# A change to a kernel

A Trainium2 kernel in Tile for eight cores. Each change is traced through the code before it is run; then its result is given, and at the end why.

## The inputs

From the reference program:

~~~python
kernel_name = 'mk_xattn_ffn_d1_seqx_r8_830582'
~~~

The reference program's inputs, by name, type and shape, before any split over the cores:

~~~text
x: bfloat16 [128, 64, 128]
ctx_1024: bfloat16 [128, 64, 128]
L0_xattn_Wq: bfloat16 [128, 128]
L0_xattn_bq: bfloat16 [128]
L0_xattn_Wk: bfloat16 [128, 128]
L0_xattn_bk: bfloat16 [128]
L0_xattn_Wv: bfloat16 [128, 128]
L0_xattn_bv: bfloat16 [128]
L0_xattn_Wo: bfloat16 [128, 128]
L0_xattn_bo: bfloat16 [128]
L0_ffn_weight: bfloat16 [128, 128]
L0_ffn_bias: bfloat16 [128]
L0_ffn_so_conv_w: bfloat16 [32, 4]
L0_ffn_so_conv_b: bfloat16 [32]
L0_ffn_so_gamma: bfloat16 [32]
L0_ffn_so_beta: bfloat16 [32]
L0_ffn_so_lin_w: bfloat16 [128, 32]
L0_ffn_so_lin_b: bfloat16 [128]
L0_ffn_si_conv_w: bfloat16 [32, 4]
L0_ffn_si_conv_b: bfloat16 [32]
L0_ffn_si_gamma: bfloat16 [32]
L0_ffn_si_beta: bfloat16 [32]
L0_ffn_si_lin_w: bfloat16 [128, 32]
L0_ffn_si_lin_b: bfloat16 [128]
~~~

## The kernel

This version passes the check below.

~~~python
import ml_dtypes
import numpy as np
from concourse import mybir
F32 = mybir.dt.float32
BF16 = mybir.dt.bfloat16
ACTF = mybir.ActivationFunctionType
ALU = mybir.AluOpType
AX = mybir.AxisListType
EPS = 1e-5
NEG = -3.0e38
def input_shard_spec():
    return {
        "x": (("core_a", "core_b", "hbm"), None, None),
        "ctx_1024": (("core_a", "core_b", "hbm"), None, None),
    }
def _const_bf16():
    ident = np.eye(128, dtype=np.float32)
    ones_row = np.zeros((128, 128), np.float32)
    ones_row[0] = 1.0
    return np.concatenate([ident, ones_row], axis=1).astype(ml_dtypes.bfloat16)
def _const_f32():
    d = np.arange(128)
    mq = ((d[:, None] // 8) % 4 == np.arange(4)[None, :]).astype(np.float32)
    mb = (d[:, None] // 64 == np.arange(2)[None, :]).astype(np.float32)
    mbr = ((d[:, None] // 32) % 2 == np.arange(2)[None, :]).astype(np.float32)
    m4 = (d[:, None] // 4 == np.arange(32)[None, :]).astype(np.float32)
    return np.concatenate([mq, mb, mbr, m4], axis=1)
def _const_late():
    d = np.arange(128)
    fold = (d[:, None] % 64 == d[None, :] % 64).astype(np.float32) / 16.0
    ident = np.eye(128, dtype=np.float32)
    one = np.ones((128, 128), np.float32)
    epsr = np.tile(np.array([[0.0, EPS / 8.0]], np.float32), (128, 8))
    return np.concatenate([fold, ident, one, epsr], axis=1)
def kernel(tc, ins, outs):
    nc = tc.nc
    x, ctx, out = ins["x"], ins["ctx_1024"], outs[0]
    groups = [list(range(8))]
    d_cb = nc.inline_tensor(_const_bf16(), name="d_cb")
    d_cf = nc.inline_tensor(_const_f32(), name="d_cf")
    d_cl = nc.inline_tensor(_const_late(), name="d_cl")
    PE = nc.tensor
    isq = 1.0 / float(np.sqrt(np.float32(8.0)))
    def row(n):
        return ins[n].rearrange("(o d) -> o d", o=1)
    with (
        tc.sbuf_pool(name="w", bufs=1) as wp,
        tc.sbuf_pool(name="big", bufs=1) as bp,
        tc.sbuf_pool(name="work", bufs=3) as kp,
        tc.psum_pool(name="ps", bufs=2) as pp,
    ):
        x_sb = bp.tile([128, 4, 2, 128], BF16, name="x_sb")
        c_sb = bp.tile([128, 8, 128], BF16, name="c_sb")
        cb = wp.tile([128, 256], BF16, name="cb")
        cf = wp.tile([128, 40], F32, name="cf")
        cl = wp.tile([128, 400], F32, name="cl")
        wq = [wp.tile([128, 128], BF16, name="w_" + n) for n in "qkvo"]
        wff = wp.tile([128, 128], BF16, name="wff")
        lin = wp.tile([128, 2, 2, 32], BF16, name="lin")
        rowsA = wp.tile([3, 128], BF16, name="rowsA")
        rowsB = wp.tile([4, 128], BF16, name="rowsB")
        lrow = wp.tile([1, 512], BF16, name="lrow")
        every = wp.tile([128, 8, 2], F32, name="every")
        gath = bp.tile([128, 4, 8, 256], BF16, name="gath")
        xv = x.rearrange("(G b) (p tt) d -> G (b p) tt d", G=4, tt=2).rearrange("G p tt d -> p G tt d")
        cv = ctx.rearrange("(T b) k d -> T (b k) d", b=2).rearrange("T p d -> p T d")
        nc.scalar.dma_start(out=cb[:], in_=d_cb[:, :])
        nc.sync.dma_start(out=x_sb[:, 0:2, :, :], in_=xv[:, 0:2, :, :])
        nc.sync.dma_start(out=x_sb[:, 2:4, :, :], in_=xv[:, 2:4, :, :])
        nc.scalar.dma_start(out=c_sb[:, 0:4, :], in_=cv[:, 0:4, :])
        nc.sync.dma_start(out=wq[1][:], in_=ins["L0_xattn_Wk"][:, :])
        nc.sync.dma_start(out=wq[0][:], in_=ins["L0_xattn_Wq"][:, :])
        nc.sync.dma_start(out=cf[:], in_=d_cf[:, :])
        nc.sync.dma_start(out=wq[2][:], in_=ins["L0_xattn_Wv"][:, :])
        g = nc.gpsimd
        for i, n in enumerate(["bq", "bk", "bv"]):
            g.dma_start(out=rowsA[i : i + 1, :], in_=row("L0_xattn_" + n))
        nc.sync.dma_start(out=c_sb[:, 4:8, :], in_=cv[:, 4:8, :])
        nc.sync.dma_start(out=wq[3][:], in_=ins["L0_xattn_Wo"][:, :])
        for i, n in enumerate(["so", "si"]):
            g.dma_start(out=rowsB[0:1, i * 32 : i * 32 + 32], in_=row(f"L0_ffn_{n}_gamma"))
            g.dma_start(out=rowsB[1:2, i * 32 : i * 32 + 32], in_=row(f"L0_ffn_{n}_beta"))
            g.dma_start(out=rowsB[2 + i : 3 + i, :], in_=ins[f"L0_ffn_{n}_conv_w"].rearrange("(o g) f -> o (g f)", o=1))
        nc.sync.dma_start(out=lrow[:, 384:512], in_=row("L0_xattn_bo"))
        nc.sync.dma_start(out=cl[:], in_=d_cl[:, :])
        nc.sync.dma_start(out=wff[:], in_=ins["L0_ffn_weight"][:, :])
        for i, n in enumerate(["so", "si"]):
            nc.sync.dma_start(out=lin[:, 0, i, :], in_=ins[f"L0_ffn_{n}_lin_w"][:, :])
            nc.sync.dma_start(out=lrow[:, i * 128 : i * 128 + 128], in_=row(f"L0_ffn_{n}_lin_b"))
        nc.sync.dma_start(out=lrow[:, 256:384], in_=row("L0_ffn_bias"))
        ident, ones1 = cb[:, 0:128], cb[0:1, 128:256]
        c_mq, c_mb, c_mbr, c_m4 = cf[:, 0:4], cf[:, 4:6], cf[:, 6:8], cf[:, 8:40]
        c_fold, c_idf, c_one1, c_eps = cl[:, 0:128], cl[:, 128:256], cl[0:1, 256:384], cl[0:1, 384:400]
        ET = mybir.EngineType
        with (
            tc.collective(replica_groups=groups, shared_outs=[every[:], gath[:]], sems=5) as cc,
            tc.manual_schedule(engines={ET.PE, ET.DVE, ET.Activation, ET.Pool}),
        ):
            V, A, P = nc.vector, nc.scalar, nc.gpsimd
            A.preload_act_table(ACTF.Sqrt)
            warm = wp.tile([128, 128], BF16, name="warm")
            V.memset(warm[:], 0.0)
            wm_ps = pp.tile([128, 128], F32, name="wm_ps", tag="av")
            def spin(n):
                for _ in range(n):
                    PE.matmul(wm_ps[:], warm[:], warm[:], start=True, stop=True)
            spin(26)
            epsc = wp.tile([128, 1], F32, name="epsc")
            V.memset(epsc[:], EPS)
            half = wp.tile([128, 4], F32, name="half")
            V.memset(half[:], -0.5)
            st1 = bp.tile([128, 8, 6], F32, name="st1")
            mv1 = bp.tile([128, 8, 2], F32, name="mv1")
            rs1 = bp.tile([128, 8], F32, name="rs1")
            ve1 = bp.tile([128, 4], F32, name="ve1")
            xn1 = bp.tile([128, 8, 128], BF16, name="xn1")
            x8 = x_sb[:].rearrange("p a b d -> p (a b) d")
            wT = wp.tile([128, 4, 128], BF16, name="wT")
            ctxT = bp.tile([128, 8, 128], BF16, name="ctxT")
            kT = bp.tile([128, 1024], BF16, name="kT")
            vall = bp.tile([128, 8, 16, 2, 9], BF16, name="vall")
            xnT = bp.tile([128, 8, 128], BF16, name="xnT")
            qT = bp.tile([128, 1024], BF16, name="qT")
            qbd = bp.tile([128, 4, 1024], BF16, name="qbd")
            colsA = wp.tile([128, 3], F32, name="colsA")
            def stats1(r):
                for i in r:
                    V.bn_stats(st1[:, i, :], x8[:, i, :])
            def aggr1(r):
                for i in r:
                    V.bn_aggr(mv1[:, i, :], st1[:, i, :])
            def apply1(r):
                for i in r:
                    V.tensor_scalar(xn1[:, i, :], x8[:, i, :], mv1[:, i, 0:1], rs1[:, i : i + 1], ALU.subtract, ALU.mult)
            def wtr(i):
                t = pp.tile([128, 128], BF16, name="wT_ps", tag="mm")
                PE.transpose(t[:], wq[i][:], ident)
                return lambda: A.copy(wT[:, i, :], t[:])
            def ctx_tr(hf):
                t = pp.tile([128, 4, 128], BF16, name="t_ps", tag="sc", bufs=3)
                for i in range(4):
                    PE.transpose(t[:, i, :], c_sb[:, hf * 4 + i, :], ident)
                d = ctxT[:, hf * 4 : hf * 4 + 4, :]
                return (lambda: A.copy(d, t[:])) if hf == 0 else (lambda: V.tensor_copy(d, t[:]))
            def x_tr(hf):
                t = pp.tile([128, 4, 128], BF16, name="xt_ps", tag="mm")
                for i in range(4):
                    PE.transpose(t[:, i, :], xn1[:, hf * 4 + i, :], ident)
                return lambda: V.tensor_copy(xnT[:, hf * 4 : hf * 4 + 4, :], t[:])
            def k_proj(hf):
                t = pp.tile([128, 512], F32, name="k_ps", tag="sc", bufs=3)
                PE.matmul(t[:], wT[:, 1, :], ctxT[:, hf * 4 : hf * 4 + 4, :], start=True, stop=True)
                return lambda: A.activation(kT[:, hf * 512 : hf * 512 + 512], t[:], ACTF.Identity, bias=colsA[:, 1:2])
            def v_proj(hf):
                t = pp.tile([128, 4, 128], F32, name="v_ps", tag="mm")
                for i in range(4):
                    PE.matmul(t[:, i, :], ctxT[:, hf * 4 + i, :], wT[:, 2, :], start=True, stop=True)
                src = t[:].rearrange("p t (h e) -> p t h e", e=8)
                d = vall[:, hf * 4 : hf * 4 + 4, :, :, :]
                return (
                    lambda: A.activation(d[:, :, :, 0, 0:8], src, ACTF.Copy, scale=c_mb[:, 0:1]),
                    lambda: V.tensor_scalar(d[:, :, :, 1, 0:8], src, c_mb[:, 1:2], None, ALU.mult),
                )
            def q_proj(G, n):
                t = pp.tile([128, 256 * n], F32, name="q_ps", tag="sc", bufs=3)
                for i in range(n):
                    PE.matmul(
                        t[:, i * 256 : i * 256 + 256], wT[:, 0, :],
                        xnT[:, (G + i) * 2 : (G + i) * 2 + 2, :].rearrange("d t p -> d p t"), start=True, stop=True)
                cs = slice(G * 256, (G + n) * 256)
                def ev():
                    if G == 0:
                        V.tensor_scalar(qT[:, cs], t[:], colsA[:, 0:1], None, ALU.add)
                    else:
                        A.activation(qT[:, cs], t[:], ACTF.Identity, bias=colsA[:, 0:1])
                def mask():
                    for j in range(4):
                        V.tensor_scalar(qbd[:, j, cs], qT[:, cs], c_mq[:, j : j + 1], None, ALU.mult)
                return ev, mask
            oT = bp.tile([128, 4, 256], BF16, name="oT")
            xb = bp.tile([128, 4, 2, 128], F32, name="xb")
            x1 = bp.tile([128, 4, 2, 128], F32, name="x1")
            fx = bp.tile([128, 4, 2, 2, 128], BF16, name="fx")
            xn2T = bp.tile([128, 4, 2, 128], BF16, name="xn2T")
            xc_ps = pp.tile([128, 512], F32, name="xc_ps", tag="xc", bufs=1)
            bst = bp.tile([128, 2, 6], F32, name="bst")
            cmat = wp.tile([128, 2, 32], BF16, name="cmat")
            S = {}
            def scores(G, pair):
                for gq in pair:
                    S["sc", G, gq] = pp.tile([128, 512], F32, name="sc", tag="sc", bufs=3)
                for T2 in range(2):
                    for gq in pair:
                        for b2 in range(2):
                            c0 = G * 256 + T2 * 128 + b2 * 64
                            pr = slice(gq * 32, gq * 32 + 32)
                            PE.matmul(
                                S["sc", G, gq][b2 * 64 : b2 * 64 + 64, T2 * 256 : T2 * 256 + 256],
                                kT[pr, c0 : c0 + 64], qbd[pr, :, c0 : c0 + 64],
                                start=True, stop=True, tile_position=(gq * 32, b2 * 64))
            def ex(G, gq):
                pt = kp.tile([128, 2, 4, 64], BF16, name="pt", tag="pt", bufs=6)
                A.activation(pt[:].rearrange("p b c d -> p (b c d)"), S["sc", G, gq][:], ACTF.Exp, scale=isq)
                S["pt", G, gq] = pt
            def avmm(G, pair):
                if pair == QA:
                    S["av", G] = pp.tile([128, 2, 2, 8, 9], F32, name="av", tag="av")
                for T2 in range(2):
                    for j in range(4):
                        for gq in pair:
                            h2, hp = gq // 2, (gq % 2) * 4 + j
                            PE.matmul(
                                S["av", G][h2 * 64 : h2 * 64 + 64, T2, :, hp, :], S["pt", G, gq][:, T2, j, :],
                                vall[:, G * 2 + T2, gq * 4 + j, :, :], start=True, stop=True,
                                tile_position=(0, h2 * 64))
            QA, QB = (0, 2), (1, 3)
            def norm_o(G):
                rl = kp.tile([128, 32], F32, name="rl", tag="rl")
                o = kp.tile([128, 2, 2, 8, 8], BF16, name="o", tag="o")
                avv = S["av", G][:].rearrange("p a b c e -> p (a b c) e")
                V.reciprocal(rl[:], avv[:, :, 8])
                V.tensor_tensor(
                    o[:].rearrange("p a b c e -> p (a b c) e"), avv[:, :, 0:8],
                    rl[:].unsqueeze(2).broadcast_to([128, 32, 8]), ALU.mult)
                S["o", G] = o
            def otr(G):
                oT_ps = pp.tile([128, 256], F32, name="oT_ps", tag="mm")
                for T2 in range(2):
                    for b2 in range(2):
                        for h2 in range(2):
                            c0 = T2 * 128 + b2 * 64
                            PE.matmul(
                                oT_ps[h2 * 64 : h2 * 64 + 64, c0 : c0 + 64],
                                S["o", G][:, T2, b2, :, :].rearrange("p a b -> p (a b)"),
                                ident[:, h2 * 64 : h2 * 64 + 64], start=True, stop=True, tile_position=(0, h2 * 64))
                return lambda: A.copy(oT[:, G, :], oT_ps[:])
            def wo(G):
                t = pp.tile([128, 2, 128], F32, name="wo_ps", tag="mm")
                for tt in range(2):
                    PE.matmul(
                        t[:, tt, :], oT[:, G, :].rearrange("p (a b) -> p a b", b=2)[:, :, tt], wT[:, 3, :],
                        start=True, stop=True)
                return lambda: V.tensor_tensor(x1[:, G, :, :], t[:], xb[:, G, :, :], ALU.add)
            def ln2a(G):
                st = kp.tile([128, 2, 6], F32, name="st2", tag="st2")
                mv = kp.tile([128, 2, 2], F32, name="mv2", tag="mv2")
                ve = kp.tile([128, 2], F32, name="ve2", tag="ve2")
                rs = kp.tile([128, 2], F32, name="rs2", tag="rs2")
                for i in range(2):
                    V.bn_stats(st[:, i, :], x1[:, G, i, :])
                for i in range(2):
                    V.bn_aggr(mv[:, i, :], st[:, i, :])
                V.tensor_scalar(ve[:], mv[:, :, 1], EPS, None, ALU.add)
                P.tensor_tensor(rs[:], ve[:], half[:, 0:2], ALU.pow)
                S["ln2", G] = mv, rs
            def ln2b(G):
                mv, rs = S["ln2", G]
                for i in range(2):
                    V.tensor_scalar(
                        fx[:, G, i, 1, :], x1[:, G, i, :], mv[:, i, 0:1], rs[:, i : i + 1], ALU.subtract, ALU.mult)
            def x2tr(G):
                t = pp.tile([128, 2, 128], BF16, name="x2t_ps", tag="mm")
                for tt in range(2):
                    PE.transpose(t[:, tt, :], fx[:, G, tt, 1, :], ident)
                return lambda: A.copy(xn2T[:, G, :, :], t[:])
            def conv(G):
                hf = G // 2
                hs = slice(hf * 64, hf * 64 + 64)
                cs = slice((G % 2) * 256, (G % 2) * 256 + 256)
                PE.matmul(
                    xc_ps[hs, cs], cmat[:].rearrange("p a b -> p (a b)"),
                    xn2T[:, G, :, :].rearrange("p a b -> p (a b)"), start=True, stop=True, tile_position=(0, hf * 64))
                return lambda: V.bn_stats(bst[hs, G % 2, :], xc_ps[hs, cs])
            stats1(range(0, 4))
            aggr1(range(0, 4))
            A.activation(rs1[:, 0:4], mv1[:, 0:4, 1], ACTF.Sqrt, bias=epsc[:])
            ev_c0 = ctx_tr(0)
            ev_c0()
            stats1(range(4, 6))
            V.reciprocal(rs1[:, 0:4], rs1[:, 0:4])
            e1 = wtr(1)
            e1()
            e0 = wtr(0)
            e0()
            spin(6)
            apply1(range(0, 4))
            ca_ps = pp.tile([128, 3], BF16, name="ca_ps", tag="mm")
            PE.transpose(ca_ps[:], rowsA[:], ident[0:3, 0:3])
            V.tensor_copy(colsA[:], ca_ps[:])
            ev_k0 = k_proj(0)
            ev_k0()
            A.preload_act_table(ACTF.Exp)
            ev_x0 = x_tr(0)
            ev_x0()
            spin(4)
            ev_q0, mask0 = q_proj(0, 1)
            ev_q1, mask1 = q_proj(1, 1)
            stats1(range(6, 8))
            aggr1(range(4, 8))
            V.tensor_scalar(ve1[:], mv1[:, 4:8, 1], EPS, None, ALU.add)
            P.tensor_tensor(rs1[:, 4:8], ve1[:], half[:], ALU.pow)
            for b2 in range(2):
                P.tensor_copy(
                    vall[:, :, :, b2, 8].rearrange("p a b -> p (a b)"), c_mb[:, b2 : b2 + 1].broadcast_to([128, 128]))
            ev_q0()
            e2 = wtr(2)
            e2()
            mask0()
            spin(6)
            va, vb = v_proj(0)
            va()
            scores(0, QA)
            ex(0, 0)
            vb()
            ev_q1()
            scores(0, (1,))
            ex(0, 2)
            mask1()
            ex(0, 1)
            scores(0, (3,))
            apply1(range(4, 8))
            e3 = wtr(3)
            ex(0, 3)
            e3()
            avmm(0, QA)
            ev_x1 = x_tr(1)
            ev_x1()
            scores(1, QA)
            ex(1, 0)
            ev_c1 = ctx_tr(1)
            ev_c1()
            avmm(0, QB)
            norm_o(0)
            ev_q2, mask2 = q_proj(2, 2)
            ex(1, 2)
            ev_q2()
            ot0 = otr(0)
            ot0()
            bvb = wp.tile([128, 128], BF16, name="bvb")
            V.tensor_copy(bvb[:], colsA[:, 2:3].broadcast_to([128, 128]))
            mask2()
            bo_ps = pp.tile([128, 128], F32, name="bo_ps", tag="mm")
            PE.matmul(bo_ps[:], ones1, lrow[:, 384:512], start=True, stop=False)
            PE.matmul(bo_ps[:], bvb[:], wT[:, 3, :], start=False, stop=True)
            bo2 = wp.tile([128, 128], F32, name="bo2")
            V.tensor_copy(bo2[:], bo_ps[:])
            for G in range(4):
                P.tensor_tensor(
                    xb[:, G, :, :], x_sb[:, G, :, :], bo2[:].unsqueeze(1).broadcast_to([128, 2, 128]), ALU.add)
            scores(1, QB)
            ev_k1 = k_proj(1)
            ex(1, 1)
            ev_k1()
            ex(1, 3)
            avmm(1, QA)
            va, vb = v_proj(1)
            va()
            vb()
            scores(2, QA)
            x1f = wo(0)
            x1f()
            ln2a(0)
            ex(2, 0)
            avmm(1, QB)
            norm_o(1)
            ex(2, 2)
            V.tensor_copy(rowsB[0:2, 64:128], rowsB[0:2, 0:64])
            cb_ps = pp.tile([128, 4], BF16, name="cb_ps", tag="mm")
            PE.transpose(cb_ps[:], rowsB[:], ident[0:4, 0:4])
            colsB = wp.tile([128, 4], F32, name="colsB")
            V.tensor_copy(colsB[:], cb_ps[:])
            for br in range(2):
                V.tensor_scalar(cmat[:, br, :], c_m4, colsB[:, 2 + br : 3 + br], None, ALU.mult)
            scores(2, QB)
            ot1 = otr(1)
            ex(2, 1)
            ot1()
            ln2b(0)
            ex(2, 3)
            x1f = wo(1)
            avmm(2, QA)
            x2e = x2tr(0)
            x2e()
            x1f()
            ln2a(1)
            scores(3, QA)
            ex(3, 0)
            cv0 = conv(0)
            avmm(2, QB)
            cv0()
            norm_o(2)
            ex(3, 2)
            scores(3, QB)
            ot2 = otr(2)
            ln2b(1)
            ex(3, 1)
            ot2()
            ex(3, 3)
            x1f = wo(2)
            avmm(3, QA)
            x2e = x2tr(1)
            x2e()
            x1f()
            ln2a(2)
            cv1 = conv(1)
            avmm(3, QB)
            cv1()
            norm_o(3)
            ot3 = otr(3)
            ot3()
            ln2b(2)
            x1f = wo(3)
            x2e = x2tr(2)
            x2e()
            x1f()
            ln2a(3)
            cv2 = conv(2)
            cv2()
            ln2b(3)
            x2e = x2tr(3)
            x2e()
            cv3 = conv(3)
            cv3()
            bmv = kp.tile([128, 2], F32, name="bmv", tag="bmv")
            V.bn_aggr(bmv[:], bst[:].rearrange("p a b -> p (a b)"))
            pay = wp.tile([128, 2], F32, name="pay")
            A.mul(pay[:, 0:1], bmv[:, 0:1], -1.0)
            V.scalar_tensor_tensor(pay[:, 1:2], bmv[:, 0:1], bmv[:, 0:1], bmv[:, 1:2], ALU.mult, ALU.add)
            inc = cc.remote_dma_broadcast_einops(every[:], pay[:], remote_sem=cc.sems[4], repeat="R p f -> S p R f")
            cc.wait_inc(cc.sems[4], inc, acquire=[every[:]])
            A.preload_act_table(ACTF.Gelu)
            P.tensor_copy(lin[:, 1, :, :], lin[:, 0, :, :])
            lt_ps = pp.tile([128, 128], BF16, name="lt_ps", tag="mm")
            PE.transpose(lt_ps[:], lin[:].rearrange("c a b g -> c (a b g)"), ident)
            LIN = wp.tile([128, 2, 128], BF16, name="LIN")
            for br in range(2):
                V.tensor_scalar(LIN[:, br, :], lt_ps[:], c_mbr[:, br : br + 1], None, ALU.mult)
            for G in range(4):
                fu_ps = pp.tile([128, 2, 128], F32, name="fu_ps", tag="sc", bufs=3)
                for tt in range(2):
                    PE.matmul(fu_ps[:, tt, :], xn2T[:, G, tt, :], wff[:], start=True, stop=True)
                V.tensor_copy(fx[:, G, :, 0, :], fu_ps[:])
            s_ps = pp.tile([128, 8, 2], F32, name="s_ps", tag="av")
            s2 = s_ps[:].rearrange("p a b -> p (a b)")
            PE.matmul(s2, c_one1, c_eps, start=True, stop=False)
            PE.matmul(s2, c_fold, every[:].rearrange("p a b -> p (a b)"), start=False, stop=True)
            sm = kp.tile([128, 2], F32, name="sm", tag="sm")
            V.tensor_reduce(sm[:], s_ps[:].rearrange("p r s -> p s r"), axis=AX.X, op=ALU.add)
            vv = kp.tile([128, 1], F32, name="vv", tag="vv")
            V.scalar_tensor_tensor(vv[:], sm[:, 0:1], sm[:, 0:1], sm[:, 1:2], ALU.mult, ALU.subtract)
            V.tensor_scalar(vv[:], vv[:], -1.0, EPS, ALU.mult, ALU.max)
            rstd = kp.tile([128, 1], F32, name="rstd", tag="rstd")
            P.tensor_tensor(rstd[:], vv[:], half[:, 0:1], ALU.pow)
            scl = kp.tile([128, 1], F32, name="scl", tag="scl")
            V.tensor_tensor(scl[:], rstd[:], colsB[:, 0:1], ALU.mult)
            shf = kp.tile([128, 1], F32, name="shf", tag="shf")
            V.scalar_tensor_tensor(shf[:], scl[:], sm[:, 0:1], colsB[:, 1:2], ALU.mult, ALU.add)
            xa = bp.tile([128, 512], BF16, name="xa")
            for cs in (slice(0, 128), slice(128, 512)):
                A.activation(xa[:, cs], xc_ps[:, cs], ACTF.Gelu, bias=shf[:], scale=scl[:])
            y = bp.tile([128, 4, 2, 128], BF16, name="y")
            ov = out.rearrange("(R G b) (p t) d -> G (b p) R (t d)", R=8, G=4, t=2)
            lgs = bp.tile([128, 8, 2, 128], F32, name="lgs")
            mx = bp.tile([128, 8, 2, 32], F32, name="mx")
            nm = bp.tile([128, 8, 2], F32, name="nm")
            ll = bp.tile([128, 8, 2], F32, name="ll")
            rl = bp.tile([128, 8, 2], F32, name="rl8")
            T = {}
            def logits(t):
                hf = t // 4
                c0 = (t % 4) * 128
                lg = pp.tile([128, 256], F32, name="lg", tag="sc", bufs=3)
                PE.matmul(lg[:], ones1, lrow[:, 0:256], start=True, stop=False)
                PE.matmul(
                    lg[:], xa[hf * 64 : hf * 64 + 64, c0 : c0 + 128],
                    LIN[hf * 64 : hf * 64 + 64, :, :].rearrange("p a b -> p (a b)"),
                    start=False, stop=True, tile_position=(hf * 64, 0))
                d = lgs[:, t, :, :].rearrange("p a b -> p (a b)")
                return (lambda: V.tensor_copy(d, lg[:])) if t == 0 else (lambda: A.copy(d, lg[:]))
            def vmax(t, r):
                for br in (1, 0):
                    V.max(mx[:, t, br, r * 8 : r * 8 + 8], lgs[:, t, br, :] if r == 0 else T["wk", t, br][:])
            def vrep(t, r):
                for br in (1, 0):
                    if r == 0:
                        T["wk", t, br] = kp.tile([128, 128], F32, name="wk", tag="wk", bufs=4)
                    wk = T["wk", t, br]
                    V.match_replace(
                        wk[:], mx[:, t, br, r * 8 : r * 8 + 8], lgs[:, t, br, :] if r == 0 else wk[:], NEG)
            def exps(t):
                A.mul(nm[:, t, :], mx[:, t, :, 0], -1.0)
                e = kp.tile([128, 2, 128], F32, name="e", tag="e")
                for br in (1, 0):
                    A.activation(
                        e[:, br, :], lgs[:, t, br, :], ACTF.Exp, bias=nm[:, t, br : br + 1],
                        accum_out=ll[:, t, br : br + 1])
                T["e", t] = e
            def efm(t):
                ef = kp.tile([128, 2, 128], F32, name="ef", tag="ef")
                P.tensor_tensor(ef[:], T["e", t][:], fx[:, t // 2, t % 2, :, :], ALU.mult)
                T["ef", t] = ef
            def diag(t):
                dg = kp.tile([128, 2, 128], BF16, name="dg", tag="dg")
                for br in (1, 0):
                    A.mul(dg[:, br, :], ident, rl[:, t, br : br + 1])
                T["dg", t] = dg
            def gate_pool(t):
                gm = kp.tile([128, 2, 128], BF16, name="gm", tag="gm")
                mk = kp.tile([128, 2, 128], F32, name="mk", tag="mk")
                for br in (1, 0):
                    P.tensor_scalar(mk[:, br, :], lgs[:, t, br, :], mx[:, t, br, 31:32], None, ALU.is_ge)
                P.tensor_tensor(gm[:], mk[:], T["ef", t][:], ALU.mult)
                T["gm", t] = gm
            def gate_dve(t):
                gm = kp.tile([128, 2, 128], BF16, name="gm", tag="gm")
                for br in (1, 0):
                    V.scalar_tensor_tensor(
                        gm[:, br, :], lgs[:, t, br, :], mx[:, t, br, 31:32], T["ef", t][:, br, :], ALU.is_ge, ALU.mult)
                T["gm", t] = gm
            def fin(t):
                G, tt = t // 2, t % 2
                gm, dg = T["gm", t], T["dg", t]
                y_ps = pp.tile([128, 128], F32, name="y_ps", tag="mm")
                xt_ps = pp.tile([128, 128], F32, name="xst_ps", tag="av")
                PE.matmul(y_ps[:], c_idf, x1[:, G, tt, :], start=True, stop=False)
                PE.matmul(y_ps[:], ones1, lrow[:, 256:384], start=False, stop=False)
                PE.matmul(xt_ps[:], gm[:, 1, :], dg[:, 1, :], start=True, stop=True)
                PE.matmul(y_ps[:], dg[:, 0, :], gm[:, 0, :], start=False, stop=False)
                xsT = kp.tile([128, 128], BF16, name="xsT", tag="xsT")
                A.copy(xsT[:], xt_ps[:])
                PE.matmul(y_ps[:], xsT[:], wff[:], start=False, stop=True)
                return lambda: A.copy(y[:, G, tt, :], y_ps[:])
            def send(G):
                inc = cc.remote_dma_broadcast_einops(
                    gath[:, G, :, :], y[:, G, :, :].rearrange("p a b -> p (a b)"), remote_sem=cc.sems[G],
                    repeat="R p f -> S p R f")
                cc.wait_inc(cc.sems[G], inc, acquire=[gath[:, G, :, :]])
                nc.sync.dma_start(out=ov[G], in_=gath[:, G, :, :])
            cp0 = logits(0)
            cp0()
            cp1 = logits(1)
            cp1()
            A.preload_act_table(ACTF.Exp)
            for t in range(8):
                vmax(t, 0)
                exps(t)
                vrep(t, 0)
                vmax(t, 1)
                if t + 2 < 8:
                    logits(t + 2)()
                if t > 0:
                    gate_pool(t - 1)
                    yev = fin(t - 1)
                efm(t)
                vrep(t, 1)
                vmax(t, 2)
                vrep(t, 2)
                V.reciprocal(rl[:, t, :], ll[:, t, :])
                diag(t)
                if t > 0:
                    yev()
                    if t % 2 == 0:
                        send(t // 2 - 1)
                vmax(t, 3)
            gate_dve(7)
            fin(7)()
            send(3)
~~~

## The check

Each version is built for the chip and then run in the instruction-level simulator with its race detector on. The run must end, and the outputs must be finite and agree with the reference within bounds. A version can fail by a data race, a semaphore race, a deadlock, NaN or inf, wrong values, a read of memory that it has not written, or a refusal by the build. The simulator fills memory that was never written with NaN and refuses most reads of bytes that still belong to an earlier tile. Tile gives a tile its slot at its first write; tiles of one tag take their slots in the order in which the code first writes them, while other ready work may be reordered; a deadlock over slots is found when the kernel is built.

## Change 1, to the kernel above

~~~diff
--- before.py
+++ after.py
@@ -61,12 +61,16 @@
         rowsB = wp.tile([4, 128], BF16, name="rowsB")
         lrow = wp.tile([1, 512], BF16, name="lrow")
         every = wp.tile([128, 8, 2], F32, name="every")
-        gath = bp.tile([128, 4, 8, 256], BF16, name="gath")
+        gath = bp.tile([128, 3, 8, 256], BF16, name="gath")
+        gath3 = bp.tile([64, 2, 8, 256], BF16, name="gath3")
         xv = x.rearrange("(G b) (p tt) d -> G (b p) tt d", G=4, tt=2).rearrange("G p tt d -> p G tt d")
         cv = ctx.rearrange("(T b) k d -> T (b k) d", b=2).rearrange("T p d -> p T d")
         nc.scalar.dma_start(out=cb[:], in_=d_cb[:, :])
         nc.sync.dma_start(out=x_sb[:, 0:2, :, :], in_=xv[:, 0:2, :, :])
-        nc.sync.dma_start(out=x_sb[:, 2:4, :, :], in_=xv[:, 2:4, :, :])
+        nc.sync.dma_start(out=x_sb[:, 2, :, :], in_=xv[:, 2, :, :])
+        nc.sync.dma_start(
+            out=x_sb[:, 3, :, :],
+            in_=x.rearrange("(G b) s d -> G (b s) d", G=4)[3].rearrange("(tt p) d -> p tt d", tt=2))
         nc.scalar.dma_start(out=c_sb[:, 0:4, :], in_=cv[:, 0:4, :])
         nc.sync.dma_start(out=wq[1][:], in_=ins["L0_xattn_Wk"][:, :])
         nc.sync.dma_start(out=wq[0][:], in_=ins["L0_xattn_Wq"][:, :])
@@ -93,14 +97,14 @@
         c_fold, c_idf, c_one1, c_eps = cl[:, 0:128], cl[:, 128:256], cl[0:1, 256:384], cl[0:1, 384:400]
         ET = mybir.EngineType
         with (
-            tc.collective(replica_groups=groups, shared_outs=[every[:], gath[:]], sems=5) as cc,
+            tc.collective(replica_groups=groups, shared_outs=[every[:], gath[:], gath3[:]], sems=6) as cc,
             tc.manual_schedule(engines={ET.PE, ET.DVE, ET.Activation, ET.Pool}),
         ):
             V, A, P = nc.vector, nc.scalar, nc.gpsimd
             A.preload_act_table(ACTF.Sqrt)
             warm = wp.tile([128, 128], BF16, name="warm")
             V.memset(warm[:], 0.0)
-            wm_ps = pp.tile([128, 128], F32, name="wm_ps", tag="av")
+            wm_ps = pp.tile([128, 128], F32, name="wm_ps", tag="av", bufs=1)
             def spin(n):
                 for _ in range(n):
                     PE.matmul(wm_ps[:], warm[:], warm[:], start=True, stop=True)
@@ -123,6 +127,9 @@
             qT = bp.tile([128, 1024], BF16, name="qT")
             qbd = bp.tile([128, 4, 1024], BF16, name="qbd")
             colsA = wp.tile([128, 3], F32, name="colsA")
+            for b2 in range(2):
+                P.tensor_copy(
+                    vall[:, :, :, b2, 8].rearrange("p a b -> p (a b)"), c_mb[:, b2 : b2 + 1].broadcast_to([128, 128]))
             def stats1(r):
                 for i in r:
                     V.bn_stats(st1[:, i, :], x8[:, i, :])
@@ -135,9 +142,9 @@
             def wtr(i):
                 t = pp.tile([128, 128], BF16, name="wT_ps", tag="mm")
                 PE.transpose(t[:], wq[i][:], ident)
-                return lambda: A.copy(wT[:, i, :], t[:])
+                return lambda f=A.copy: f(wT[:, i, :], t[:])
             def ctx_tr(hf):
-                t = pp.tile([128, 4, 128], BF16, name="t_ps", tag="sc", bufs=3)
+                t = pp.tile([128, 4, 128], BF16, name="t_ps", tag="mm")
                 for i in range(4):
                     PE.transpose(t[:, i, :], c_sb[:, hf * 4 + i, :], ident)
                 d = ctxT[:, hf * 4 : hf * 4 + 4, :]
@@ -148,7 +155,7 @@
                     PE.transpose(t[:, i, :], xn1[:, hf * 4 + i, :], ident)
                 return lambda: V.tensor_copy(xnT[:, hf * 4 : hf * 4 + 4, :], t[:])
             def k_proj(hf):
-                t = pp.tile([128, 512], F32, name="k_ps", tag="sc", bufs=3)
+                t = pp.tile([128, 512], F32, name="k_ps", **({"tag": "sc", "bufs": 2} if hf == 0 else {"tag": "mm"}))
                 PE.matmul(t[:], wT[:, 1, :], ctxT[:, hf * 4 : hf * 4 + 4, :], start=True, stop=True)
                 return lambda: A.activation(kT[:, hf * 512 : hf * 512 + 512], t[:], ACTF.Identity, bias=colsA[:, 1:2])
             def v_proj(hf):
@@ -159,14 +166,16 @@
                 d = vall[:, hf * 4 : hf * 4 + 4, :, :, :]
                 return (
                     lambda: A.activation(d[:, :, :, 0, 0:8], src, ACTF.Copy, scale=c_mb[:, 0:1]),
-                    lambda: V.tensor_scalar(d[:, :, :, 1, 0:8], src, c_mb[:, 1:2], None, ALU.mult),
+                    (lambda: V.tensor_scalar(d[:, :, :, 1, 0:8], src, c_mb[:, 1:2], None, ALU.mult)) if hf == 0 else
+                    (lambda: A.activation(d[:, :, :, 1, 0:8], src, ACTF.Copy, scale=c_mb[:, 1:2])),
                 )
             def q_proj(G, n):
-                t = pp.tile([128, 256 * n], F32, name="q_ps", tag="sc", bufs=3)
+                t = pp.tile([128, 256 * n], F32, name="q_ps", **({"tag": "sc", "bufs": 2} if G < 2 else {"tag": "mm"}))
                 for i in range(n):
+                    src = xnT[:, (G + i) * 2 : (G + i) * 2 + 2, :]
                     PE.matmul(
                         t[:, i * 256 : i * 256 + 256], wT[:, 0, :],
-                        xnT[:, (G + i) * 2 : (G + i) * 2 + 2, :].rearrange("d t p -> d p t"), start=True, stop=True)
+                        src if G + i == 3 else src.rearrange("d t p -> d p t"), start=True, stop=True)
                 cs = slice(G * 256, (G + n) * 256)
                 def ev():
                     if G == 0:
@@ -188,7 +197,7 @@
             S = {}
             def scores(G, pair):
                 for gq in pair:
-                    S["sc", G, gq] = pp.tile([128, 512], F32, name="sc", tag="sc", bufs=3)
+                    S["sc", G, gq] = pp.tile([128, 512], F32, name="sc", tag="sc", bufs=2)
                 for T2 in range(2):
                     for gq in pair:
                         for b2 in range(2):
@@ -204,7 +213,7 @@
                 S["pt", G, gq] = pt
             def avmm(G, pair):
                 if pair == QA:
-                    S["av", G] = pp.tile([128, 2, 2, 8, 9], F32, name="av", tag="av")
+                    S["av", G] = pp.tile([128, 2, 2, 8, 9], F32, name="av", tag="av", bufs=1)
                 for T2 in range(2):
                     for j in range(4):
                         for gq in pair:
@@ -237,9 +246,9 @@
             def wo(G):
                 t = pp.tile([128, 2, 128], F32, name="wo_ps", tag="mm")
                 for tt in range(2):
-                    PE.matmul(
-                        t[:, tt, :], oT[:, G, :].rearrange("p (a b) -> p a b", b=2)[:, :, tt], wT[:, 3, :],
-                        start=True, stop=True)
+                    src = oT[:, G, tt * 128 : tt * 128 + 128] if G == 3 else (
+                        oT[:, G, :].rearrange("p (a b) -> p a b", b=2)[:, :, tt])
+                    PE.matmul(t[:, tt, :], src, wT[:, 3, :], start=True, stop=True)
                 return lambda: V.tensor_tensor(x1[:, G, :, :], t[:], xb[:, G, :, :], ALU.add)
             def ln2a(G):
                 st = kp.tile([128, 2, 6], F32, name="st2", tag="st2")
@@ -282,31 +291,27 @@
             e1()
             e0 = wtr(0)
             e0()
-            spin(6)
+            spin(4)
             apply1(range(0, 4))
-            ca_ps = pp.tile([128, 3], BF16, name="ca_ps", tag="mm")
+            stats1(range(6, 8))
+            ev_k0 = k_proj(0)
+            ev_x0 = x_tr(0)
+            ca_ps = pp.tile([128, 3], BF16, name="ca_ps", tag="av", bufs=1)
             PE.transpose(ca_ps[:], rowsA[:], ident[0:3, 0:3])
             V.tensor_copy(colsA[:], ca_ps[:])
-            ev_k0 = k_proj(0)
             ev_k0()
+            ev_x0()
+            e2 = wtr(2)
+            aggr1(range(4, 8))
+            A.activation(rs1[:, 4:8], mv1[:, 4:8, 1], ACTF.Sqrt, bias=epsc[:])
             A.preload_act_table(ACTF.Exp)
-            ev_x0 = x_tr(0)
-            ev_x0()
+            e2(V.tensor_copy)
             spin(4)
             ev_q0, mask0 = q_proj(0, 1)
             ev_q1, mask1 = q_proj(1, 1)
-            stats1(range(6, 8))
-            aggr1(range(4, 8))
-            V.tensor_scalar(ve1[:], mv1[:, 4:8, 1], EPS, None, ALU.add)
-            P.tensor_tensor(rs1[:, 4:8], ve1[:], half[:], ALU.pow)
-            for b2 in range(2):
-                P.tensor_copy(
-                    vall[:, :, :, b2, 8].rearrange("p a b -> p (a b)"), c_mb[:, b2 : b2 + 1].broadcast_to([128, 128]))
             ev_q0()
-            e2 = wtr(2)
-            e2()
             mask0()
-            spin(6)
+            spin(4)
             va, vb = v_proj(0)
             va()
             scores(0, QA)
@@ -315,119 +320,100 @@
             ev_q1()
             scores(0, (1,))
             ex(0, 2)
+            V.reciprocal(rs1[:, 4:8], rs1[:, 4:8])
+            apply1(range(4, 8))
             mask1()
+            ev_c1 = ctx_tr(1)
             ex(0, 1)
             scores(0, (3,))
-            apply1(range(4, 8))
-            e3 = wtr(3)
-            ex(0, 3)
-            e3()
-            avmm(0, QA)
             ev_x1 = x_tr(1)
             ev_x1()
+            ev_c1()
+            ex(0, 3)
+            avmm(0, QA)
             scores(1, QA)
+            ev_q2, mask2 = q_proj(2, 2)
+            ev_q2()
             ex(1, 0)
-            ev_c1 = ctx_tr(1)
-            ev_c1()
             avmm(0, QB)
             norm_o(0)
-            ev_q2, mask2 = q_proj(2, 2)
+            mask2()
             ex(1, 2)
-            ev_q2()
-            ot0 = otr(0)
-            ot0()
+            ev_k1 = k_proj(1)
+            ev_k1()
+            scores(1, QB)
+            ex(1, 1)
+            e3 = wtr(3)
+            e3(A.copy)
+            ot = otr(0)
+            ot()
+            va, vb = v_proj(1)
+            ex(1, 3)
+            va()
+            vb()
             bvb = wp.tile([128, 128], BF16, name="bvb")
-            V.tensor_copy(bvb[:], colsA[:, 2:3].broadcast_to([128, 128]))
-            mask2()
+            P.tensor_copy(bvb[:], colsA[:, 2:3].broadcast_to([128, 128]))
             bo_ps = pp.tile([128, 128], F32, name="bo_ps", tag="mm")
             PE.matmul(bo_ps[:], ones1, lrow[:, 384:512], start=True, stop=False)
             PE.matmul(bo_ps[:], bvb[:], wT[:, 3, :], start=False, stop=True)
             bo2 = wp.tile([128, 128], F32, name="bo2")
             V.tensor_copy(bo2[:], bo_ps[:])
-            for G in range(4):
+            P.tensor_tensor(
+                xb[:, 0, :, :], x_sb[:, 0, :, :], bo2[:].unsqueeze(1).broadcast_to([128, 2, 128]), ALU.add)
+            P.tensor_copy(rowsB[0:2, 64:128], rowsB[0:2, 0:64])
+            x1e = wo(0)
+            colsB = wp.tile([128, 4], F32, name="colsB")
+            x2e = None
+            for G in range(1, 4):
+                avmm(G, QA)
+                if G < 3:
+                    scores(G + 1, QA)
+                    ex(G + 1, 0)
+                if x2e:
+                    x2e()
+                x1e()
+                ln2a(G - 1)
                 P.tensor_tensor(
                     xb[:, G, :, :], x_sb[:, G, :, :], bo2[:].unsqueeze(1).broadcast_to([128, 2, 128]), ALU.add)
-            scores(1, QB)
-            ev_k1 = k_proj(1)
-            ex(1, 1)
-            ev_k1()
-            ex(1, 3)
-            avmm(1, QA)
-            va, vb = v_proj(1)
-            va()
-            vb()
-            scores(2, QA)
-            x1f = wo(0)
-            x1f()
-            ln2a(0)
-            ex(2, 0)
-            avmm(1, QB)
-            norm_o(1)
-            ex(2, 2)
-            V.tensor_copy(rowsB[0:2, 64:128], rowsB[0:2, 0:64])
-            cb_ps = pp.tile([128, 4], BF16, name="cb_ps", tag="mm")
-            PE.transpose(cb_ps[:], rowsB[:], ident[0:4, 0:4])
-            colsB = wp.tile([128, 4], F32, name="colsB")
-            V.tensor_copy(colsB[:], cb_ps[:])
-            for br in range(2):
-                V.tensor_scalar(cmat[:, br, :], c_m4, colsB[:, 2 + br : 3 + br], None, ALU.mult)
-            scores(2, QB)
-            ot1 = otr(1)
-            ex(2, 1)
-            ot1()
-            ln2b(0)
-            ex(2, 3)
-            x1f = wo(1)
-            avmm(2, QA)
-            x2e = x2tr(0)
+                avmm(G, QB)
+                norm_o(G)
+                if G < 3:
+                    ex(G + 1, 2)
+                    scores(G + 1, QB)
+                    ex(G + 1, 1)
+                if x2e:
+                    cv = conv(G - 2)
+                    cv()
+                else:
+                    cb_ps = pp.tile([128, 4], BF16, name="cb_ps", tag="mm")
+                    PE.transpose(cb_ps[:], rowsB[:], ident[0:4, 0:4])
+                    V.tensor_copy(colsB[:], cb_ps[:])
+                    for br in range(2):
+                        V.tensor_scalar(cmat[:, br, :], c_m4, colsB[:, 2 + br : 3 + br], None, ALU.mult)
+                ot = otr(G)
+                ot()
+                ln2b(G - 1)
+                if G < 3:
+                    ex(G + 1, 3)
+                x1e = wo(G)
+                x2e = x2tr(G - 1)
+            x1e()
             x2e()
-            x1f()
-            ln2a(1)
-            scores(3, QA)
-            ex(3, 0)
-            cv0 = conv(0)
-            avmm(2, QB)
-            cv0()
-            norm_o(2)
-            ex(3, 2)
-            scores(3, QB)
-            ot2 = otr(2)
-            ln2b(1)
-            ex(3, 1)
-            ot2()
-            ex(3, 3)
-            x1f = wo(2)
-            avmm(3, QA)
-            x2e = x2tr(1)
-            x2e()
-            x1f()
-            ln2a(2)
-            cv1 = conv(1)
-            avmm(3, QB)
-            cv1()
-            norm_o(3)
-            ot3 = otr(3)
-            ot3()
-            ln2b(2)
-            x1f = wo(3)
-            x2e = x2tr(2)
-            x2e()
-            x1f()
             ln2a(3)
-            cv2 = conv(2)
-            cv2()
+            cv = conv(2)
+            cv()
             ln2b(3)
             x2e = x2tr(3)
             x2e()
-            cv3 = conv(3)
-            cv3()
+            cv = conv(3)
+            cv()
             bmv = kp.tile([128, 2], F32, name="bmv", tag="bmv")
             V.bn_aggr(bmv[:], bst[:].rearrange("p a b -> p (a b)"))
             pay = wp.tile([128, 2], F32, name="pay")
             A.mul(pay[:, 0:1], bmv[:, 0:1], -1.0)
             V.scalar_tensor_tensor(pay[:, 1:2], bmv[:, 0:1], bmv[:, 0:1], bmv[:, 1:2], ALU.mult, ALU.add)
-            inc = cc.remote_dma_broadcast_einops(every[:], pay[:], remote_sem=cc.sems[4], repeat="R p f -> S p R f")
-            cc.wait_inc(cc.sems[4], inc, acquire=[every[:]])
+            inc = cc.remote_dma_broadcast_einops(every[:], pay[:], remote_sem=cc.sems[5], repeat="R p f -> S p R f")
+            cc.wait_inc(cc.sems[5], inc, acquire=[every[:]])
             A.preload_act_table(ACTF.Gelu)
             P.tensor_copy(lin[:, 1, :, :], lin[:, 0, :, :])
             lt_ps = pp.tile([128, 128], BF16, name="lt_ps", tag="mm")
@@ -435,15 +421,18 @@
             LIN = wp.tile([128, 2, 128], BF16, name="LIN")
             for br in range(2):
                 V.tensor_scalar(LIN[:, br, :], lt_ps[:], c_mbr[:, br : br + 1], None, ALU.mult)
-            for G in range(4):
-                fu_ps = pp.tile([128, 2, 128], F32, name="fu_ps", tag="sc", bufs=3)
+            def full(G):
+                fu_ps = pp.tile([128, 2, 128], F32, name="fu_ps", tag="sc", bufs=2)
                 for tt in range(2):
                     PE.matmul(fu_ps[:, tt, :], xn2T[:, G, tt, :], wff[:], start=True, stop=True)
-                V.tensor_copy(fx[:, G, :, 0, :], fu_ps[:])
-            s_ps = pp.tile([128, 8, 2], F32, name="s_ps", tag="av")
+                (V.tensor_copy if G == 0 else A.copy)(fx[:, G, :, 0, :], fu_ps[:])
+            for G in range(3):
+                full(G)
+            s_ps = pp.tile([128, 8, 2], F32, name="s_ps", tag="av", bufs=1)
             s2 = s_ps[:].rearrange("p a b -> p (a b)")
             PE.matmul(s2, c_one1, c_eps, start=True, stop=False)
             PE.matmul(s2, c_fold, every[:].rearrange("p a b -> p (a b)"), start=False, stop=True)
+            full(3)
             sm = kp.tile([128, 2], F32, name="sm", tag="sm")
             V.tensor_reduce(sm[:], s_ps[:].rearrange("p r s -> p s r"), axis=AX.X, op=ALU.add)
             vv = kp.tile([128, 1], F32, name="vv", tag="vv")
@@ -458,8 +447,11 @@
             xa = bp.tile([128, 512], BF16, name="xa")
             for cs in (slice(0, 128), slice(128, 512)):
                 A.activation(xa[:, cs], xc_ps[:, cs], ACTF.Gelu, bias=shf[:], scale=scl[:])
-            y = bp.tile([128, 4, 2, 128], BF16, name="y")
+            y = bp.tile([128, 3, 2, 128], BF16, name="y")
+            y3 = bp.tile([64, 2, 256], BF16, name="y3")
             ov = out.rearrange("(R G b) (p t) d -> G (b p) R (t d)", R=8, G=4, t=2)
+            ov3 = out.rearrange("(R G b) s d -> G R (b s) d", R=8, G=4)[3].rearrange(
+                "R (tt p par) d -> tt p R (par d)", tt=2, par=2)
             lgs = bp.tile([128, 8, 2, 128], F32, name="lgs")
             mx = bp.tile([128, 8, 2, 32], F32, name="mx")
             nm = bp.tile([128, 8, 2], F32, name="nm")
@@ -469,7 +461,7 @@
             def logits(t):
                 hf = t // 4
                 c0 = (t % 4) * 128
-                lg = pp.tile([128, 256], F32, name="lg", tag="sc", bufs=3)
+                lg = pp.tile([128, 256], F32, name="lg", tag="sc", bufs=2)
                 PE.matmul(lg[:], ones1, lrow[:, 0:256], start=True, stop=False)
                 PE.matmul(
                     lg[:], xa[hf * 64 : hf * 64 + 64, c0 : c0 + 128],
@@ -509,33 +501,57 @@
                 mk = kp.tile([128, 2, 128], F32, name="mk", tag="mk")
                 for br in (1, 0):
                     P.tensor_scalar(mk[:, br, :], lgs[:, t, br, :], mx[:, t, br, 31:32], None, ALU.is_ge)
+                if t == 6:
+                    efm(7)
                 P.tensor_tensor(gm[:], mk[:], T["ef", t][:], ALU.mult)
                 T["gm", t] = gm
-            def gate_dve(t):
-                gm = kp.tile([128, 2, 128], BF16, name="gm", tag="gm")
-                for br in (1, 0):
-                    V.scalar_tensor_tensor(
-                        gm[:, br, :], lgs[:, t, br, :], mx[:, t, br, 31:32], T["ef", t][:, br, :], ALU.is_ge, ALU.mult)
-                T["gm", t] = gm
+            def gate_dve(t, br):
+                if br == 1:
+                    T["gm", t] = kp.tile([128, 2, 128], BF16, name="gm", tag="gm")
+                V.scalar_tensor_tensor(
+                    T["gm", t][:, br, :], lgs[:, t, br, :], mx[:, t, br, 31:32], T["ef", t][:, br, :],
+                    ALU.is_ge, ALU.mult)
             def fin(t):
                 G, tt = t // 2, t % 2
                 gm, dg = T["gm", t], T["dg", t]
-                y_ps = pp.tile([128, 128], F32, name="y_ps", tag="mm")
-                xt_ps = pp.tile([128, 128], F32, name="xst_ps", tag="av")
-                PE.matmul(y_ps[:], c_idf, x1[:, G, tt, :], start=True, stop=False)
-                PE.matmul(y_ps[:], ones1, lrow[:, 256:384], start=False, stop=False)
+                last = G == 3
+                y_ps = pp.tile([64, 2, 512] if last else [128, 1, 128], F32, name="y_ps", tag="sc2" if last else "mm", bufs=1 if last else 2)
+                xt_ps = pp.tile([128, 128], F32, name="xst_ps", tag="av", bufs=1)
+                def acc(lhsT, rhs, start=False, stop=False):
+                    for par in range(2 if last else 1):
+                        w = lhsT.rearrange("p (a b) -> p a b", b=2)[:, :, par] if last else lhsT
+                        PE.matmul(y_ps[:, par, 0:128], w, rhs, start=start, stop=stop)
+                if last:
+                    for par in range(2):
+                        sl = lambda m: m.rearrange("p (a b) -> p a b", b=2)[:, :, par]
+                        PE.matmul(y_ps[:, par, 0:128], sl(c_idf), x1[:, G, tt, :], start=True, stop=False)
+                        PE.matmul(y_ps[:, par, 0:128], sl(ones1), lrow[:, 256:384], start=False, stop=False)
+                else:
+                    acc(c_idf, x1[:, G, tt, :], start=True)
+                    acc(ones1, lrow[:, 256:384])
                 PE.matmul(xt_ps[:], gm[:, 1, :], dg[:, 1, :], start=True, stop=True)
-                PE.matmul(y_ps[:], dg[:, 0, :], gm[:, 0, :], start=False, stop=False)
                 xsT = kp.tile([128, 128], BF16, name="xsT", tag="xsT")
                 A.copy(xsT[:], xt_ps[:])
-                PE.matmul(y_ps[:], xsT[:], wff[:], start=False, stop=True)
-                return lambda: A.copy(y[:, G, tt, :], y_ps[:])
+                if last:
+                    acc(xsT[:], wff[:])
+                    if t == 7:
+                        vmax7so()
+                    acc(dg[:, 0, :], gm[:, 0, :], stop=True)
+                    return lambda: A.copy(y3[:, tt, :].rearrange("p (a b) -> p a b", a=2), y_ps[:, :, 0:128])
+                acc(dg[:, 0, :], gm[:, 0, :])
+                acc(xsT[:], wff[:], stop=True)
+                return lambda: A.copy(y[:, G, tt, :], y_ps[:, 0, :])
             def send(G):
                 inc = cc.remote_dma_broadcast_einops(
                     gath[:, G, :, :], y[:, G, :, :].rearrange("p a b -> p (a b)"), remote_sem=cc.sems[G],
                     repeat="R p f -> S p R f")
                 cc.wait_inc(cc.sems[G], inc, acquire=[gath[:, G, :, :]])
                 nc.sync.dma_start(out=ov[G], in_=gath[:, G, :, :])
+            def send3(tt):
+                inc = cc.remote_dma_broadcast_einops(
+                    gath3[:, tt, :, :], y3[:, tt, :], remote_sem=cc.sems[3 + tt], repeat="R p f -> S p R f")
+                cc.wait_inc(cc.sems[3 + tt], inc, acquire=[gath3[:, tt, :, :]])
+                nc.sync.dma_start(out=ov3[tt], in_=gath3[:, tt, :, :])
             cp0 = logits(0)
             cp0()
             cp1 = logits(1)
@@ -551,7 +567,8 @@
                 if t > 0:
                     gate_pool(t - 1)
                     yev = fin(t - 1)
-                efm(t)
+                if t < 7:
+                    efm(t)
                 vrep(t, 1)
                 vmax(t, 2)
                 vrep(t, 2)
@@ -559,9 +576,16 @@
                 diag(t)
                 if t > 0:
                     yev()
-                    if t % 2 == 0:
-                        send(t // 2 - 1)
-                vmax(t, 3)
-            gate_dve(7)
+                    if t == 7:
+                        send3(0)
+                    elif t > 2 and t % 2 == 1:
+                        send((t - 3) // 2)
+                if t < 7:
+                    vmax(t, 3)
+            V.max(mx[:, 7, 1, 24:32], T["wk", 7, 1][:])
+            gate_dve(7, 1)
+            def vmax7so():
+                V.max(mx[:, 7, 0, 24:32], T["wk", 7, 0][:])
+                gate_dve(7, 0)
             fin(7)()
-            send(3)
+            send3(1)
~~~

### Trace

1. The diff in order.
- `gath` shrinks to three groups and `gath3` [64,2,8,256] is added. Group 3 of `x_sb` loads with another token mapping.
- `shared_outs` gains `gath3`, and sems go from 5 to 6.
- `wm_ps` in tag "av" gets `bufs=1`.
- The ones columns of `vall` are written earlier on Pool.
- `wtr`'s lambda takes the copy function. `ctx_tr` moves to "mm". `k_proj` and `q_proj` go to "sc" with 2 bufs or to "mm".
- `v_proj(1)` evacuates on ScalarE. `q_proj` and `wo` get contiguous halves for G=3.
- `scores` uses 2 "sc" buffers, and "av" tiles use 1.
- The prologue is reordered: `ca_ps` moves to "av", and the second rstd uses Sqrt plus reciprocal.
- The group pipeline becomes a loop.
- The `every` semaphore becomes index 5. `full(G)` replaces the fu loop.
- `y3`, `ov3`, `send3` and a two-bank `y_ps` in new tag "sc2" appear.
- `efm(7)` moves into `gate_pool(6)`, and `gate_dve` is split by branch.
- The send schedule changes.

2. PSUM space. "mm" has 2 banks, "av" 1, "sc" 2 and "xc" 1. "sc2" is [64,2,512] F32, which is 4096 bytes per partition, or 2 banks. The sum is 8 banks, exactly what the Trainium skill's page on PSUM gives per partition. The space question closes without a fault.

3. Group 3 token mapping. The load gives tile `tt` tokens `tt*128 + p`. In attention, `q_proj` for G+i==3 takes `xnT` tiles in plain order, so qT columns are token-ordered. The other groups interleave pairs by `d p t`. `wo(3)` takes `oT[:, 3, tt*128:...]`, which matches. `fin` splits rows by parity into 64 partitions, and `ov3` is `(tt p par)` with `(par d)` in the free dimension. The indices agree.

4. `vall` ones columns. They are written from `c_mb`, part of `cf`, which a tracked DMA loads. `v_proj` writes only columns 0:8. This closes.

5. Tag "av" with one slot. Could a tile still be in use when the next takes the slot? `wm_ps` is first written by `spin(26)`. Later PE code, in order from the `spin(4)` after `e0()` on, is:
- `spin(4)` after `e0()`;
- `k_proj(0)` and `x_tr(0)`;
- `PE.transpose(ca_ps[:], rowsA[:], ident[0:3, 0:3])` with `tag="av", bufs=1`;
- `wtr(2)`;
- `spin(4)` again, which writes `wm_ps[:]`;
- two `q_proj` calls, then another `spin(4)`.

The one slot belongs to `wm_ps` until all of its accessors are done, and the last is the final `spin(4)`. `ca_ps` needs that slot for its first write, which stands before two later spins on the same engine.

6. Does anything place those spins ahead of the transpose? PE is listed in `tc.manual_schedule(engines={ET.PE, ...})`, so its stream is taken as the written one. The transpose then waits for the release of `wm_ps`, and the release waits for matmuls queued behind the transpose. In the version before, `ca_ps` was in "mm", and "av" had two slots with `av` of group 0 first written after the last spin. That cycle is new.

7. Tag "sc" with two slots. `k_proj(0)` takes slot 0, `q_proj(0,1)` slot 1, and `q_proj(1,1)` slot 0 once `ev_k0` has run. `scores(0, QA)` makes gq 0 (slot 1, freed by `ev_q0` on VectorE) and gq 2 (slot 0, freed by `ev_q1`).
- `ev_q1` is `A.activation(qT[:, cs], t[:], ...)` for G=1, and stands on ScalarE after `ex(0, 0)`.
- `ex(0, 0)` reads the whole gq 0 tile, including the half at T2=1.
- On PE, the loop `for T2 ... for gq in pair` puts gq 2 at T2=0 before gq 0 at T2=1.

So gq 2 waits for `ev_q1`, which waits for `ex(0, 0)`, which waits for gq 0 at T2=1, queued behind gq 2. In the written order this is a second cycle. With three buffers gq 2 had the slot that `ev_k0` freed or one already free, so it did not arise.

8. Tag "mm" in the loop. At G=1, `wo(0)` is live until `x1e()`. `cb_ps`, `otr(1)`, `wo(1)` and `x2tr(0)` then follow. `otr(1)` reuses the slot freed by `x1e()`, `wo(1)` the one freed by `colsB`, and `x2tr(0)` the one freed by `ot()`. At G=2, `x2e()` and `x1e()` run before `conv(0)` and `otr(2)`. No cycle stands here.

9. Tail. `gate_pool(6)` calls `efm(7)` after `exps(7)` has set `T["e", 7]`. `gate_dve(7,0)` is emitted inside `fin(7)` before `acc(dg[:, 0, :], gm[:, 0, :], stop=True)`, so its read is covered. The two `par` accumulations lie in separate 2 KiB banks, so neither start flag clears the other's bits.

10. Sends. For t=3 the `elif` calls `send(0)` and for t=5 `send(1)`. At t=7 the first branch, `if t == 7: send3(0)`, is taken and the `elif` is skipped. After the loop only `send3(1)` follows. Is `send(2)` issued anywhere? No line calls it, so the rows `ov[2]` are never written although `y[:, 2]` is computed. If the kernel ran, those output rows would hold unwritten memory, NaN in the simulator. Semaphore indices 3, 4 and 5 are otherwise distinct.

11. Weighing. Two slot cycles, through "av" and "sc", are met when the kernel is built. The missing `send(2)` would show only at the end of a run. Were the PE order free to change, both cycles could dissolve and the unwritten rows would decide instead. With PE under the manual schedule the cycles stand, and the one at `ca_ps` comes first. The forecast is a slot deadlock at build.

Verdict before the run: it deadlocks (chance of passing: 2 in 100).

### Result

The version deadlocked.

~~~text
concourse.bass_interp.DeadlockException: Deadlock detected!
Tile ca_ps_254 (needed by I-255, InstMatmult from kernel.py::300) is waiting for a slot of tag 'av' of pool 'ps' (bufs=1); all of that tag's slots are held by wm_ps_159.
If the tiles on a line above must be live at the same time, raise bufs= for their tag or give some of them another tag.
Core 0, ins I-256, InstTensorCopy from kernel.py::301 deadlocked waiting for instruction I-255, InstMatmult from kernel.py::300 to complete in instruction I-256
Core 0, ins I-257, InstActivation from kernel.py::160 deadlocked waiting for instruction I-256, InstTensorCopy from kernel.py::301 to complete in instruction I-257
Core 0, ins I-258, InstTensorCopy from kernel.py::156 deadlocked waiting for instruction I-256, InstTensorCopy from kernel.py::301 to start in instruction I-258
Core 0, ins I-260, InstMatmult from kernel.py::144 deadlocked waiting for instruction I-255, InstMatmult from kernel.py::300 to start in instruction I-260
Core 0, ins I-261, InstBNStatsAggregate from kernel.py::138 deadlocked waiting for instruction I-258, InstTensorCopy from kernel.py::156 to start in instruction I-261
Core 0, ins I-262, InstBNStatsAggregate from kernel.py::138 deadlocked waiting for instruction I-261, InstBNStatsAggregate from kernel.py::138 to start in instruction I-262
Core 0, ins I-263, InstBNStatsAggregate from kernel.py::138 deadlocked waiting for instruction I-262, InstBNStatsAggregate from kernel.py::138 to start in instruction I-263
Core 0, ins I-265, InstActivation from kernel.py::306 deadlocked waiting for instruction I-261, InstBNStatsAggregate from kernel.py::138 to complete in instruction I-265
Core 0, ins I-265, InstActivation from kernel.py::306
~~~

## Trying a fix

Steps 5 and 6 name the fault: `ca_ps_254` at I-255 waits for the only "av" slot, held by `wm_ps_159`. `wm_ps` needs another tag; "xc" is untouched until `conv(0)`. The same patch mends step 7's "sc" cycle and step 10's missing `send(2)`.

~~~diff
--- before.py
+++ after.py
@@ -105,5 +105,5 @@
             warm = wp.tile([128, 128], BF16, name="warm")
             V.memset(warm[:], 0.0)
-            wm_ps = pp.tile([128, 128], F32, name="wm_ps", tag="av", bufs=1)
+            wm_ps = pp.tile([128, 128], F32, name="wm_ps", tag="xc", bufs=1)
             def spin(n):
                 for _ in range(n):
@@ -315,8 +315,8 @@
             va, vb = v_proj(0)
             va()
+            ev_q1()
             scores(0, QA)
             ex(0, 0)
             vb()
-            ev_q1()
             scores(0, (1,))
             ex(0, 2)
@@ -577,8 +577,8 @@
                 if t > 0:
                     yev()
+                    if t > 2 and t % 2 == 1:
+                        send((t - 3) // 2)
                     if t == 7:
                         send3(0)
-                    elif t > 2 and t % 2 == 1:
-                        send((t - 3) // 2)
                 if t < 7:
                     vmax(t, 3)
~~~

All spins precede the first write of `xc_ps`, so "xc" serves both tiles and the total stays 8 banks. With `ev_q1` first, both "sc" slots are free for `scores(0, QA)`. Later first writes in "mm", "sc", "av" and "sc2" all follow enough releases. At t=7, `y[:, 2]` is complete before `send(2)`. The remaining risk is the 64-partition broadcast into `gath3`. Chance of passing: 84 in 100.

The patched version passed the check.

The run confirms that the patched version builds, ends and agrees with the reference in the simulator, the 64-partition broadcast into `gath3` included; it was not run on a chip. The patch cures the fault and keeps the single "av" slot. It gives up running `ex(0, 0)` ahead of `ev_q1` on ScalarE. Putting `ca_ps` back in "mm", where only `xt_ps` is live, would by the code also remove the "av" cycle; it was not run. No hunk was tested alone.

## Why change 1 failed

Tile gives a tile its slot at its first write, by the check's text, and the slot comes free only after the holder's last access. Under `tc.manual_schedule` PE keeps its written order, so a last access that stands behind the waiting write never comes. Before the change, `ca_ps` took its slot from "mm", a tag that no spin writes. The build stops while the instructions are being ordered, so no program exists and nothing reaches a chip.

The trace in hindsight. The forecast was right. Steps 5 and 6 decided it, and the result settles the doubt whether PE keeps its written order. The second cycle in step 7 and the missing `send(2)` of step 10 were hidden by the first stop, and neither was run alone. The patched version keeps two "sc" slots but runs `ev_q1` before `scores(0, QA)`, and it calls `send(2)` at t=7, so it has neither. Its pass does not show what either would have done by itself.

To carry over. When a change leaves a PSUM tag fewer slots under a manual schedule, find the last use of each tile whose slot a later tile must take, filler matmuls included. Check that this use neither stands behind the later tile's first write on the same engine nor waits, through other engines, for work that does.
